# A change to a kernel

A Trainium2 kernel in Tile for eight cores. Each change is traced through the code before it is run; then its result is given, and at the end why.

## The kernel

This version passes the check below. Parts that the changes do not touch are left out, as marked.

~~~python
from contextlib import ExitStack
import numpy as np
import ml_dtypes
import concourse.bass as bass
import concourse.tile as tile
from concourse import mybir
from concourse.kernels.custom_comms.mesh import (
    tile_mesh_allgather_device,
    tile_mesh_alltoall_device,
)
F32 = mybir.dt.float32
BF16 = mybir.dt.bfloat16
FP16 = mybir.dt.float16
I32 = mybir.dt.int32
U32 = mybir.dt.uint32
AF = mybir.ActivationFunctionType
OP = mybir.AluOpType
AX = mybir.AxisListType
PSUM = bass.MemoryType.PSUM
DRAM = bass.MemoryType.DRAM
GROUPS = [list(range(8))]
N, D, H, DH = 2048, 512, 16, 32
E, I0, HID, CAP = 8, 384, 2048, 512
EPS = 1e-5
VW = 528
NACT = 12
# ... lines 27 to 35 left out
def _consts():
# ... lines 37 to 45 left out
    for cb in range(4):
# ... lines 47 to 57 left out
    ix = np.zeros((128, 16, 3))
# ... lines 59 to 69 left out
    return np.concatenate(arrs, axis=1).astype(ml_dtypes.bfloat16), off
def kernel(tc, ins, outs, dbg=None):
# ... lines 72 to 83 left out
    with (
# ... lines 85 to 90 left out
        tc.tile_pool(name="dr", bufs=1, space=DRAM) as dr,
    ):
        x0 = res.tile([128, 2, D], BF16, name="x0")
        nc.sync.dma_start(out=x0[:], in_=ins["x"][:, :].rearrange("(a p) f -> p a f", p=128))
        cp = cst.tile([128, carr.shape[1]], BF16, name="cp")
        nc.scalar.dma_start(out=cp[:], in_=cdram[:, :])
        def C(k):
            o, n = coff[k]
# ... lines 99 to 106 stand in the diff
        nc.sync.dma_start(out=adjR[:], in_=ins["adj"][bass.ds(pid * 256, 256), :].rearrange("(a p) n -> p a n", p=128))
        wout = w0.tile([128, 4, D], BF16, name="wout")
        bout = cst.tile([1, D], BF16, name="bout")
        adjC = w0.tile([128, 16, 256], BF16, name="adjC")
        gw = cst.tile([128, 4, E], BF16, name="gw")
        wr = cst.tile([128, 4, E], BF16, name="wr")
        br = cst.tile([128, E], BF16, name="br")
        wg, wu, wd = [], [], []
        wm = moe_w.enter_context(tc.sbuf_pool(name="wm", bufs=1, side="right"))
        for e in range(E):
            wg.append(wm.tile([128, 4, I0], BF16, name=f"wg{e}"))
            wu.append(wm.tile([128, 4, I0], BF16, name=f"wu{e}"))
            wd.append(wm.tile([128, 3, D], BF16, name=f"wd{e}"))
# ... lines 120 to 122 left out
        zero = cst.tile([128, 1024], BF16, name="zero")
        part = [dr.tile([N, 256], BF16, name=f"part{hf}") for hf in range(2)]
        gate_ = cst.tile([1, 2], BF16, name="gate_")
        def late_loads(after):
            with tc.manual_schedule(engines={mybir.EngineType.SP}):
# ... lines 128 to 138 left out
                nc.sync.dma_start(out=b1r[:], in_=ins["L1_ffn_b1"][0].rearrange("(h p) -> h p", p=128))
                nc.sync.dma_start(out=b2b[:], in_=ins["L1_ffn_b2"][0:1, :].to_broadcast([128, D]))
                nc.sync.dma_start(out=ohe[:], in_=eye[bass.ds(pid, 1), :].rearrange("o (p e) -> (o p) e", p=128))
                for hf in range(2):
                    nc.sync.dma_start(
                        out=part[hf][:].rearrange("(g p a) f -> p g (a f)", p=128, a=4),
                        in_=zero[:].rearrange("p (o f) -> p o f", o=1).to_broadcast([128, 4, 1024]),
# ... lines 146 to 156 stand in the diff
                self.st = sm.tile([128, 2, chunks, 6], F32, name=f"ln_st{chunks}")
                self.mv = sm.tile([128, 2, 2], F32, name="ln_mv")
                self.rs = sm.tile([128, 2], F32, name="ln_rs")
            def stats(self, a, c, src):
                nc.vector.bn_stats(out=self.st[:, a, c, :], in_=src)
            def finish(self, a, post=None):
                nc.vector.bn_aggr(out=self.mv[:, a, :], in_=self.st[:, a, :, :].rearrange("p c s -> p (c s)"))
                ve = sm.tile([128, 1], F32, name="ln_ve", bufs=4)
                nc.vector.tensor_scalar(out=ve[:], in0=self.mv[:, a, 1:2], scalar1=EPS, scalar2=None, op0=OP.add)
                nc.gpsimd.tensor_tensor(out=self.rs[:, a : a + 1], in0=ve[:], in1=mhalf[:, 0:1], op=OP.pow)
                if post is not None:
                    nc.gpsimd.tensor_tensor(out=self.rs[:, a : a + 1], in0=self.rs[:, a : a + 1], in1=post, op=OP.mult)
            def apply(self, a, src, dst):
                nc.vector.tensor_scalar(
                    out=dst, in0=src, scalar1=self.mv[:, a, 0:1], scalar2=self.rs[:, a : a + 1], op0=OP.subtract, op1=OP.mult,
                )
        def transpose_rows(src, dst, a, psp, on_act):
            pt = psp.tile([128, 4, 128], BF16, name="tp", bufs=2)
            for k in range(4):
                nc.tensor.transpose(out=pt[:, k, :], in_=src[:, k * 128 : (k + 1) * 128], identity=ident)
            if on_act:
                nc.scalar.copy(out=dst[:, :, a * 128 : (a + 1) * 128], in_=pt[:])
# ... lines 179 to 201 stand in the diff
                nc.tensor.matmul(w[:], lhsT=zero[:, 0:128], rhs=zero[:, 0:512], start=True, stop=True)
        x1 = res.tile([128, 2, D], F32, name="x1")
        x2 = res.tile([128, 2, D], F32, name="x2")
        x3 = res.tile([128, 2, D], F32, name="x3")
# ... lines 206 to 212 stand in the diff
        with tc.sbuf_pool(name="ga", bufs=1) as ga, tc.sbuf_pool(name="gq", bufs=2) as gq:
            Vall = ga.tile([128, 8, 2 * VW], BF16, name="Vall")
            FT = ga.tile([128, 8, 256], BF16, name="FT")
            R = ga.tile([128, 4, 256], BF16, name="R")
            with tc.psum_pool(name="p0", bufs=1) as p0:
                xn = ga.tile([128, 2, D], BF16, name="xn")
                xnT = ga.tile([128, 4, 256], BF16, name="xnT")
                ln = Norm(1)
# ... lines 221 to 226 stand in the diff
                nc.vector.tensor_copy(out=acs[:], in_=ac[:, 0:2])
                A1 = ga.tile([128, 4, 128], BF16, name="A1")
                A2 = ga.tile([128, 4, 128], BF16, name="A2")
                mA = C("mA").rearrange("p (k c) -> p k c", k=4)
                mDf = ga.tile([128, 4], F32, name="mDf")
                for a in range(2):
                    ln.apply(a, x0[:, a, :], xn[:, a, :])
# ... lines 234 to 238 left out
                seqT = ga.tile([128, 4, 256], BF16, name="seqT")
                for cb in range(4):
                    ps = p0.tile([128, 256], F32, name="sT", bufs=2)
                    for k in range(4):
                        nc.tensor.matmul(ps[:], lhsT=wseq[:, k, cb * 128 : (cb + 1) * 128], rhs=xnT[:, k, :], start=(k == 0), stop=(k == 3))
                    if cb % 2:
                        nc.scalar.copy(out=seqT[:, cb, :], in_=ps[:])
                    else:
# ... lines 247 to 262 stand in the diff
                    s2 = p0.tile([128, 16], F32, name="small", bufs=1)
                    for cb in range(4):
                        nc.tensor.matmul(s2[:], lhsT=seqT[:, cb, sl], rhs=A2[:, cb, 0:16], start=(cb == 0), stop=(cb == 3))
                    nc.scalar.activation(out=es[:, a, :], in_=s2[:], func=AF.Exp, scale=0.2)
                    if a == 1:
                        sq = p0.tile([128, D], F32, name="sq", bufs=2)
                        for k in range(4):
                            nc.tensor.matmul(sq[:], lhsT=xnT[:, k, sl], rhs=wseq[:, k, :], start=(k == 0), stop=(k == 3))
                        sqs.append(sq)
                    v = pay[:, a, :].rearrange("p (h c) -> p h c", h=H)
                    nc.vector.tensor_tensor(
                        out=v[:, :, 0:32], in0=sqs[a][:].rearrange("p (h c) -> p h c", h=H),
                        in1=es[:, a, :].rearrange("p (h o) -> p h o", o=1).to_broadcast([128, H, DH]), op=OP.mult,
                    )
                    nc.vector.tensor_copy(out=v[:, :, 32:33], in_=es[:, a, :].rearrange("p (h o) -> p h o", o=1))
                tile_mesh_allgather_device(
# ... lines 279 to 284 stand in the diff
                EE = ga.tile([128, 256], BF16, name="EE")
                nc.scalar.activation(out=EE[:], in_=s1[:], func=AF.Exp, scale=0.8)
# ... lines 287 to 304 stand in the diff
            with (
                tc.psum_pool(name="pa", bufs=1) as pa, tc.psum_pool(name="pz", bufs=2) as pz,
            ):
                accM = [pa.tile([128, 15 * 33], F32, name=f"accM{ib}") for ib in range(2)]
                accC = pa.tile([128, 2, 33], F32, name="accC")
                def acc(ib, h):
                    return accC[:, ib, :] if h == 15 else accM[ib][:, h * 33 : h * 33 + 33]
                def zmm(dst, m, b):
                    g, sl = m % 4, 2 * (m // 4)
                    nc.tensor.matmul(
                        dst, lhsT=FTb[32 * g : 32 * g + 32, b, :],
                        rhs=R[32 * g : 32 * g + 32, sl : sl + 2, :].rearrange("p h i -> p (h i)"), start=True, stop=True,
                    )
                def attn(Q, b, heads):
                    for ib in range(2):
                        for h in heads:
                            nc.tensor.matmul(
                                acc(ib, h), lhsT=Q[:, h, ib * 128 : (ib + 1) * 128], rhs=Vb[:, b, h * 33 : h * 33 + 33],
                                start=False, stop=(b == 15), skip_group_check=True,
                            )
                def plain(b):
                    for ib in range(2):
                        nc.tensor.matmul(
# ... lines 328 to 338 stand in the diff
                        T = gq.tile([128, NACT, 256], BF16, name="T")
                        Q = gq.tile([128, H, 256], BF16, name="Q")
                    for t in range(3):
                        if b < 16:
                            z = pz.tile([128, 4, 256], F32, name="z")
                            zf = z[:].rearrange("p h i -> p (h i)")
                            zmm(zf[:, 0:512], 2 * t, b)
                            zmm(zf[:, 512:1024], 2 * t + 1, b)
                            if t != 1:
                                c = t // 2
# ... lines 349 to 375 stand in the diff
                    v = accM[ib][:].rearrange("p (h c) -> p h c", h=15)
                    nc.vector.reciprocal(out=rc[:, 0:15], in_=v[:, :, 32])
                    nc.vector.reciprocal(out=rc[:, 15:16], in_=accC[:, ib, 32:33])
                    nc.vector.tensor_tensor(
                        out=hid[:, ib, 0:480].rearrange("p (h c) -> p h c", h=15), in0=v[:, :, 0:32],
                        in1=rc[:, 0:15].rearrange("p (h o) -> p h o", o=1).to_broadcast([128, 15, 32]), op=OP.mult,
                    )
                    nc.vector.tensor_scalar(out=hid[:, ib, 480:512], in0=accC[:, ib, 0:32], scalar1=rc[:, 15:16], scalar2=None, op0=OP.mult)
            dump("hid", hid[:])
            with tc.psum_pool(name="p1", bufs=1) as p1:
                hT = ga.tile([128, 4, 256], BF16, name="hT")
# ... lines 387 to 397 stand in the diff
                    nc.scalar.activation(out=ex, in_=o[:], func=AF.Exp)
                    nc.vector.scalar_tensor_tensor(out=ex, in0=ex, scalar=1.0, in1=xm1[:, a, :], op0=OP.min, op1=OP.add)
# ... lines 400 to 405 stand in the diff
        dump("x1", x1[:])
        w1 = late.enter_context(tc.sbuf_pool(name="w1", bufs=1))
        W1 = w1.tile([128, 4, HID], BF16, name="W1")
# ... lines 409 to 429 stand in the diff
                            y = p4.tile([128, D], F32, name="y")
                            for ic in range(3):
                                nc.tensor.matmul(y[:], lhsT=aT[:, ic, a * 128 : (a + 1) * 128], rhs=wd[e][:, ic, :], start=(ic == 0), stop=(ic == 2))
                            src = x1 if e == 0 else x2
                            nc.vector.scalar_tensor_tensor(out=x2[:, a, :], in0=y[:], scalar=cw[:, a, e : e + 1], in1=src[:, a, :], op0=OP.mult, op1=OP.add)
                    for e in range(E):
                        aT = mq.tile([128, 3, 256], BF16, name="aT")
                        for ic in range(3):
                            gu = p3.tile([128, 2, 256], F32, name="gu")
                            cs = slice(ic * 128, (ic + 1) * 128)
# ... lines 440 to 446 left out
                        if e == 4:
# ... lines 448 to 450 left out
                                    nc.tensor.matmul(dg[:, a : a + 1], lhsT=sym[:, b, a * 128 : (a + 1) * 128], rhs=C("ones")[:, 0:1], start=(b == 0), stop=(b == 15))
                            dgs = sm.tile([128, 2], F32, name="dgs")
                            nc.vector.tensor_scalar(out=dgs[:], in0=dg[:], scalar1=0.5, scalar2=1.0, op0=OP.mult, op1=OP.add)
                            nc.gpsimd.tensor_tensor(out=dinv[:], in0=dgs[:], in1=mhalf[:], op=OP.pow)
                            nc.gpsimd.tensor_scalar(out=hd[:], in0=dinv[:], scalar1=0.5, scalar2=None, op0=OP.mult)
                        if prev is not None:
                            down(*prev)
                        prev = (e, aT)
                    down(*prev)
# ... lines 460 to 506 stand in the diff
            selT = fe.tile([16, 256], BF16, name="selT")
            selA = fe.tile([16, 8, 256], BF16, name="selA")
            ohb = fe.tile([16, 2], BF16, name="ohb")
            with tc.psum_pool(name="p7", bufs=1) as p7:
                ohbb = sm.tile([1, 24], BF16, name="ohbb")
                nc.vector.memset(ohbb[:], 0.0)
                nc.vector.tensor_copy(out=ohbb[:, 8:16], in_=ohe[0:1, :])
                ohp = p7.tile([16, 2], F32, name="ohp")
                nc.tensor.matmul(ohp[:, 0:1], lhsT=ohbb[:, 8:24], rhs=C("ones")[0:1, 0:1], start=True, stop=True)
                nc.tensor.matmul(ohp[:, 1:2], lhsT=ohbb[:, 0:16], rhs=C("ones")[0:1, 0:1], start=True, stop=True)
                nc.vector.tensor_copy(out=ohb[:], in_=ohp[:])
                xT4 = fe.tile([128, 4, 256], BF16, name="xT4")
# ... lines 519 to 537 stand in the diff
            ids = fe.tile([128, 4], I32, name="ids")
            with tc.psum_pool(name="p8", bufs=1) as p8:
                se = p8.tile([128, 16, 2], F32, name="se")
                selAf = selA[:].rearrange("e r t -> e (r t)")
                for b in range(16):
# ... lines 543 to 551 stand in the diff
                nc.vector.tensor_copy(out=seb[:], in_=ses[:])
                rk = p8.tile([128, 16], F32, name="rk")
                nc.tensor.matmul(rk[:], lhsT=C("ones"), rhs=csb[:], start=True, stop=False)
# ... lines 555 to 562 stand in the diff
                nc.vector.tensor_reduce(out=sb_[:], in_=ge[:, :, 1:4], axis=AX.X, op=OP.add)
                qq = fe.tile([128, 16], F32, name="qq")
                nc.vector.scalar_tensor_tensor(out=qq[:], in0=sb_[:], scalar=-128.0, in1=slot[:], op0=OP.mult, op1=OP.add)
# ... lines 566 to 573 stand in the diff
                    in0=oh4[:].rearrange("p b (s o) -> p b s o", o=1).to_broadcast([128, 16, 4, 4]),
                    in1=ixg[:].rearrange("p b (o c) -> p b o c", o=1).to_broadcast([128, 16, 4, 4]), op=OP.mult,
                )
# ... lines 577 to 583 stand in the diff
                fi = fe.tile([128, 4], F32, name="fi")
                nc.vector.scalar_tensor_tensor(out=fi[:], in0=pis[:, :, 1], scalar=256.0, in1=pis[:, :, 0], op0=OP.mult, op1=OP.add)
                nc.vector.tensor_copy(out=idg[:], in_=fi[:])
                trow = table[:].rearrange("r (a c) -> (r a) c", a=2)
                for s in range(4):
                    nc.gpsimd.indirect_dma_start(
                        out=xg[:, s, :], out_offset=None, in_=trow,
                        in_offset=bass.IndirectOffsetOnAxis(ap=idg[:, s : s + 1].bitcast(U32), axis=0),
                    )
                em = fe.tile([128, 4], F32, name="em")
                nc.vector.tensor_scalar(out=em[:], in0=pis[:, :, 2], scalar1=-4096.0, scalar2=4096.0, op0=OP.mult, op1=OP.add)
# ... lines 595 to 643 stand in the diff
~~~

## The check

Each version is built for the chip and then run in the instruction-level simulator with its race detector on. The run must end, and the outputs must be finite and agree with the reference within bounds. A version can fail by a data race, a semaphore race, a deadlock, NaN or inf, wrong values, a read of memory that it has not written, or a refusal by the build. The simulator fills memory that was never written with NaN and refuses most reads of bytes that still belong to an earlier tile. Tile gives a tile its slot at its first write; tiles of one tag take their slots in the order in which the code first writes them, while other ready work may be reordered; a deadlock over slots is found when the kernel is built.

## Change 1, to the kernel above

~~~diff
--- before.py
+++ after.py
@@ -99,8 +99,8 @@
             return cp[:, o : o + n]
         ident = C("ident")
         a12 = cst.tile([32, 2], BF16, name="a12")
-        nc.gpsimd.dma_start(out=a12[:, 0:1], in_=ins["L0_gnn_a1"][:].rearrange("(d o) -> d o", o=1))
-        nc.gpsimd.dma_start(out=a12[:, 1:2], in_=ins["L0_gnn_a2"][:].rearrange("(d o) -> d o", o=1))
+        nc.scalar.dma_start(out=a12[:, 0:1], in_=ins["L0_gnn_a1"][:].rearrange("(d o) -> d o", o=1))
+        nc.scalar.dma_start(out=a12[:, 1:2], in_=ins["L0_gnn_a2"][:].rearrange("(d o) -> d o", o=1))
         wseq = w0.tile([128, 4, D], BF16, name="wseq")
         nc.sync.dma_start(out=wseq[:], in_=ins["L0_gnn_W_seq"][:, :].rearrange("(k p) n -> p k n", p=128))
         adjR = w0.tile([128, 2, N], BF16, name="adjR")
@@ -146,11 +146,14 @@
                     )
         mhalf = cst.tile([128, 2], F32, name="mhalf")
         nc.gpsimd.memset(mhalf[:], -0.5)
-        nc.gpsimd.memset(zero[:], 0.0)
+        nc.vector.memset(zero[:, 0:512], 0.0)
         iota8 = cst.tile([128, 8], F32, name="iota8")
-        nc.gpsimd.iota(iota8[:], pattern=[[1, 8]], base=0, channel_multiplier=0, allow_small_or_imprecise_dtypes=True)
-        iotaS = cst.tile([128, CAP], FP16, name="iotaS")
-        nc.gpsimd.iota(iotaS[:], pattern=[[1, CAP]], base=1, channel_multiplier=0, allow_small_or_imprecise_dtypes=True)
+        iotaS = cst.tile([128, 128], FP16, name="iotaS")
+        def late_consts():
+            nc.gpsimd.memset(zero[:, 512:1024], 0.0)
+            nc.gpsimd.iota(iota8[:], pattern=[[1, 8]], base=0, channel_multiplier=0, allow_small_or_imprecise_dtypes=True)
+            nc.gpsimd.iota(iotaS[:], pattern=[[1, 128]], base=1, channel_multiplier=0, allow_small_or_imprecise_dtypes=True)
+            nc.gpsimd.tensor_scalar(out=xm1[:], in0=x0[:], scalar1=-1.0, scalar2=None, op0=OP.add)
         class Norm:
             def __init__(self, chunks):
                 self.chunks = chunks
@@ -179,23 +182,31 @@
             else:
                 nc.vector.tensor_copy(out=dst[:, :, a * 128 : (a + 1) * 128], in_=pt[:])
         def top2(lg, sel, wt):
-            v8 = sm.tile([128, 8], F32, name="t2_v")
-            ix = sm.tile([128, 8], U32, name="t2_i")
-            ixf = sm.tile([128, 2], F32, name="t2_f")
-            ex = sm.tile([128, 8], F32, name="t2_e")
-            nm = sm.tile([128, 1], F32, name="t2_n")
-            ssum = sm.tile([128, 1], F32, name="t2_s")
-            nc.vector.max(out=v8[:], in_=lg)
-            nc.vector.max_index(out=ix[:], in_max=v8[:], in_values=lg)
-            nc.vector.tensor_scalar(out=nm[:], in0=v8[:, 0:1], scalar1=-1.0, scalar2=None, op0=OP.mult)
-            nc.scalar.activation(out=ex[:], in_=lg, func=AF.Exp, bias=nm[:])
-            nc.vector.tensor_copy(out=ixf[:], in_=ix[:, 0:2])
-            nc.vector.tensor_scalar(out=sel, in0=iota8[:], scalar1=ixf[:, 0:1], scalar2=None, op0=OP.is_equal)
-            nc.vector.scalar_tensor_tensor(out=sel, in0=iota8[:], scalar=ixf[:, 1:2], in1=sel, op0=OP.is_equal, op1=OP.add)
-            nc.vector.tensor_tensor(out=ex[:], in0=ex[:], in1=sel, op=OP.mult)
-            nc.vector.tensor_reduce(out=ssum[:], in_=ex[:], axis=AX.X, op=OP.add)
-            nc.vector.reciprocal(out=ssum[:], in_=ssum[:])
-            nc.vector.tensor_scalar(out=wt, in0=ex[:], scalar1=ssum[:, 0:1], scalar2=None, op0=OP.mult)
+            v8 = sm.tile([128, 2, 8], F32, name="t2_v")
+            ix = sm.tile([128, 2, 8], U32, name="t2_i")
+            ixf = sm.tile([128, 2, 2], F32, name="t2_f")
+            d = sm.tile([128, 2, 1], F32, name="t2_d")
+            g = sm.tile([128, 2, 2], F32, name="t2_g")
+            oh = sm.tile([128, 2, 2, 8], F32, name="t2_o")
+            for a in range(2):
+                nc.vector.max(out=v8[:, a, :], in_=lg[:, a, :])
+            for a in range(2):
+                nc.vector.max_index(out=ix[:, a, :], in_max=v8[:, a, :], in_values=lg[:, a, :])
+            nc.vector.tensor_tensor(out=d[:], in0=v8[:, :, 1:2], in1=v8[:, :, 0:1], op=OP.subtract)
+            nc.scalar.activation(out=g[:, :, 1:2], in_=d[:], func=AF.Exp)
+            nc.vector.tensor_copy(out=ixf[:], in_=ix[:, :, 0:2])
+            for j in range(2):
+                nc.vector.tensor_tensor(
+                    out=oh[:, :, j, :], in0=iota8[:].rearrange("p (o e) -> p o e", o=1).to_broadcast([128, 2, 8]),
+                    in1=ixf[:, :, j : j + 1].to_broadcast([128, 2, 8]), op=OP.is_equal,
+                )
+            nc.vector.tensor_scalar(out=g[:, :, 0:1], in0=g[:, :, 1:2], scalar1=1.0, scalar2=None, op0=OP.add)
+            if sel is not None:
+                nc.vector.tensor_tensor(out=sel, in0=oh[:, :, 0, :], in1=oh[:, :, 1, :], op=OP.add)
+            nc.vector.reciprocal(out=g[:, :, 0:1], in_=g[:, :, 0:1])
+            nc.vector.tensor_tensor(out=oh[:, :, 1, :], in0=oh[:, :, 1, :], in1=g[:, :, 1:2].to_broadcast([128, 2, 8]), op=OP.mult)
+            nc.vector.tensor_tensor(out=oh[:, :, 1, :], in0=oh[:, :, 1, :], in1=oh[:, :, 0, :], op=OP.add)
+            nc.vector.tensor_tensor(out=wt, in0=oh[:, :, 1, :], in1=g[:, :, 0:1].to_broadcast([128, 2, 8]), op=OP.mult)
         def warm(psp, n, tag="warm", bufs=1):
             w = psp.tile([128, 512], F32, name=tag, bufs=bufs)
             for _ in range(n):
@@ -206,7 +217,6 @@
         adjT = res.tile([128, 16, 256], BF16, name="adjT")
         dinv = res.tile([128, 2], F32, name="dinv")
         xm1 = x2
-        nc.gpsimd.tensor_scalar(out=xm1[:], in0=x0[:], scalar1=-1.0, scalar2=None, op0=OP.add)
         moT = late.enter_context(tc.sbuf_pool(name="moT", bufs=1))
         sym = moT.tile([128, 16, 256], BF16, name="sym")
         late.enter_context(tc.manual_schedule(engines={mybir.EngineType.PE, mybir.EngineType.DVE, mybir.EngineType.Activation}))
@@ -221,6 +231,7 @@
                 for a in range(2):
                     ln.stats(a, 0, x0[:, a, :])
                     ln.finish(a)
+                warm(p0, 24, "sq", 2)
                 ac = p0.tile([128, 16], F32, name="small", bufs=1)
                 nc.tensor.matmul(ac[:, 0:2], lhsT=C("rep")[0:32, :], rhs=a12[:], start=True, stop=True)
                 acs = ga.tile([128, 2], F32, name="acs")
@@ -247,16 +258,16 @@
                         nc.vector.tensor_copy(out=seqT[:, cb, :], in_=ps[:])
                 pay = ga.tile([128, 2, VW], BF16, name="pay")
                 es = ga.tile([128, 2, H], F32, name="es")
+                s2T = p0.tile([128, 256], F32, name="sT", bufs=2)
+                for cb in range(4):
+                    nc.tensor.matmul(s2T[:], lhsT=A2[:, cb, :], rhs=seqT[:, cb, :], start=(cb == 0), stop=(cb == 3))
+                FTo = ga.tile([128, 256], BF16, name="FTo")
+                nc.scalar.activation(out=FTo[:], in_=s2T[:], func=AF.Exp, scale=0.8)
                 sqs = []
                 sq = p0.tile([128, D], F32, name="sq", bufs=2)
                 for k in range(4):
                     nc.tensor.matmul(sq[:], lhsT=xnT[:, k, 0:128], rhs=wseq[:, k, :], start=(k == 0), stop=(k == 3))
                 sqs.append(sq)
-                s2T = p0.tile([128, 256], F32, name="sT", bufs=2)
-                for cb in range(4):
-                    nc.tensor.matmul(s2T[:], lhsT=A2[:, cb, :], rhs=seqT[:, cb, :], start=(cb == 0), stop=(cb == 3))
-                FTo = ga.tile([128, 256], BF16, name="FTo")
-                nc.scalar.activation(out=FTo[:], in_=s2T[:], func=AF.Exp, scale=0.8)
                 tile_mesh_allgather_device(tc, FT[:], FTo[:], "R p f -> S p R f", replica_groups=GROUPS)
                 for a in range(2):
                     sl = slice(a * 128, (a + 1) * 128)
@@ -279,6 +290,7 @@
                     tc, Vall[:], pay[:].rearrange("p a c -> p (a c)"), "R p f -> S p R f", replica_groups=GROUPS
                 )
                 late_loads(Vall[0:1, 0, 0:2])
+                late_consts()
                 s1 = p0.tile([128, 256], F32, name="sT", bufs=2)
                 for cb in range(4):
                     nc.tensor.matmul(s1[:], lhsT=A1[:, cb, :], rhs=seqT[:, cb, :], start=(cb == 0), stop=(cb == 3))
@@ -287,18 +299,18 @@
                 for q in range(4):
                     nc.vector.tensor_scalar(out=R[:, q, :], in0=EE[:], scalar1=mDf[:, q : q + 1], scalar2=None, op0=OP.mult)
                 for q in range(8):
-                    pt = p0.tile([128, 2, 256], BF16, name="adt", bufs=1)
+                    pt = p0.tile([128, 4, 128], BF16, name="tp", bufs=2)
                     for bb in range(2):
                         b = q * 2 + bb
                         for a in range(2):
-                            nc.tensor.transpose(out=pt[:, bb, a * 128 : (a + 1) * 128], in_=adjR[:, a, b * 128 : (b + 1) * 128], identity=ident)
+                            nc.tensor.transpose(out=pt[:, 2 * bb + a, :], in_=adjR[:, a, b * 128 : (b + 1) * 128], identity=ident)
+                    dst = adjT[:, 2 * q : 2 * q + 2, :].rearrange("p b i -> p (b i)")
+                    src = pt[:].rearrange("p k i -> p (k i)")
                     if q % 2:
-                        nc.scalar.copy(out=adjT[:, 2 * q : 2 * q + 2, :], in_=pt[:])
+                        nc.scalar.copy(out=dst, in_=src)
                     else:
-                        nc.vector.tensor_copy(out=adjT[:, 2 * q : 2 * q + 2, :], in_=pt[:])
-                warm(p0, 14, "sq", 2)
-            for q in range(8):
-                nc.gpsimd.tensor_tensor(out=sym[:, 2 * q : 2 * q + 2, :], in0=adjC[:, 2 * q : 2 * q + 2, :], in1=adjT[:, 2 * q : 2 * q + 2, :], op=OP.add)
+                        nc.vector.tensor_copy(out=dst, in_=src)
+                warm(p0, 6, "sq", 2)
             Vb = Vall[:].rearrange("p r (a c) -> p (r a) c", a=2)
             FTb = FT[:].rearrange("p r (a c) -> p (r a) c", a=2)
             hid = ga.tile([128, 2, D], BF16, name="hid")
@@ -328,11 +340,14 @@
                             accM[ib][:, 0 : NACT * 33], lhsT=adjT[:, b, ib * 128 : (ib + 1) * 128], rhs=Vb[:, b, 0 : NACT * 33],
                             start=False, stop=False, skip_group_check=True,
                         )
-                def mul(Q, T, b, t):
-                    nc.vector.tensor_tensor(
+                def mul(eng, Q, T, b, t):
+                    eng.tensor_tensor(
                         out=Q[:, 4 * t : 4 * t + 4, :], in0=T[:, 4 * t : 4 * t + 4, :],
                         in1=adjT[:, b : b + 1, :].to_broadcast([128, 4, 256]), op=OP.mult,
                     )
+                for ib in range(2):
+                    nc.tensor.matmul(accM[ib][:], lhsT=zero[:, 0:128], rhs=zero[:, 0 : 15 * 33], start=True, stop=False, skip_group_check=True)
+                nc.tensor.matmul(accC[:].rearrange("p a c -> p (a c)"), lhsT=zero[:, 0:128], rhs=zero[:, 0:66], start=True, stop=False, skip_group_check=True)
                 prev = None
                 for b in range(17):
                     if b < 16:
@@ -349,27 +364,28 @@
                                 zc = pz.tile([128, 2, 256], F32, name="zc", bufs=1)
                                 zmm(zc[:].rearrange("p h i -> p (h i)"), 6 + c, b)
                             nc.scalar.activation(out=T[:, 4 * t : 4 * t + 4, :], in_=z[:], func=AF.Relu)
+                            if t == 0:
+                                mul(nc.gpsimd, Q, T, b, 0)
                             if t != 1:
                                 nc.vector.scalar_tensor_tensor(
                                     out=Q[:, 12 + 2 * c : 14 + 2 * c, :], in0=zc[:], scalar=1.0,
                                     in1=adjT[:, b : b + 1, :].to_broadcast([128, 2, 256]), op0=OP.max, op1=OP.mult,
                                 )
                         if t == 0 and prev is not None:
-                            mul(prev[0], prev[1], b - 1, 2)
-                        if t > 0 and b < 16:
-                            mul(Q, T, b, t - 1)
-                        if b == 0 and t == 2:
-                            for ib in range(2):
-                                nc.tensor.matmul(accM[ib][:], lhsT=zero[:, 0:128], rhs=Vb[:, 0, 0 : 15 * 33], start=True, stop=False, skip_group_check=True)
-                            nc.tensor.matmul(accC[:].rearrange("p a c -> p (a c)"), lhsT=zero[:, 0:128], rhs=Vb[:, 0, 0:66], start=True, stop=False, skip_group_check=True)
+                            mul(nc.vector, prev[0], prev[1], b - 1, 2)
+                        if t == 1 and b >= 4:
+                            for q in ((b - 4,) if b < 14 else (2 * b - 18, 2 * b - 17)):
+                                nc.vector.tensor_tensor(out=sym[:, q, :], in0=adjC[:, q, :], in1=adjT[:, q, :], op=OP.add)
+                        if t == 2 and b < 16:
+                            mul(nc.vector, Q, T, b, 1)
                         if prev is not None:
                             if t == 0:
                                 plain(b - 1)
                                 attn(prev[0], b - 1, (12, 13, 14, 15))
                             elif t == 1:
-                                attn(prev[0], b - 1, (0, 1, 2, 3, 4, 5))
+                                attn(prev[0], b - 1, (4, 5, 6, 7, 0, 1))
                             else:
-                                attn(prev[0], b - 1, (6, 7, 8, 9, 10, 11))
+                                attn(prev[0], b - 1, (2, 3, 8, 9, 10, 11))
                     prev = (Q, T) if b < 16 else None
                 for ib in range(2):
                     rc = sm.tile([128, 16], F32, name="rc")
@@ -387,11 +403,14 @@
                 xn2 = ga.tile([128, 2, D], BF16, name="xn2")
                 xT = moT.tile([128, 4, 256], BF16, name="xT")
                 ln = Norm(1)
+                os_ = [p1.tile([128, D], F32, name="o", bufs=2) for _ in range(2)]
+                warm(p1, 6)
+                for a in range(2):
+                    nc.tensor.matmul(os_[a][:], lhsT=C("ones")[0:1, :], rhs=bout[:], start=True, stop=False)
                 for a in range(2):
                     transpose_rows(hid[:, a, :], hT, a, p1, True)
                 for a in range(2):
-                    o = p1.tile([128, D], F32, name="o", bufs=2)
-                    nc.tensor.matmul(o[:], lhsT=C("ones")[0:1, :], rhs=bout[:], start=True, stop=False)
+                    o = os_[a]
                     for k in range(4):
                         nc.tensor.matmul(o[:], lhsT=hT[:, k, a * 128 : (a + 1) * 128], rhs=wout[:, k, :], start=False, stop=(k == 3))
                     ex = x3[:, a, :]
@@ -400,6 +419,7 @@
                     nc.vector.scalar_tensor_tensor(out=x1[:, a, :], in0=o[:], scalar=0.0, in1=ex, op0=OP.max, op1=OP.add)
                     ln.stats(a, 0, x1[:, a, :])
                     ln.finish(a)
+                warm(p1, 16)
                 for a in range(2):
                     ln.apply(a, x1[:, a, :], xn2[:, a, :])
                     transpose_rows(xn2[:, a, :], xT, a, p1, True)
@@ -409,21 +429,20 @@
         nc.sync.dma_start(out=W1[:], in_=ins["L1_ffn_W1"][0].rearrange("(k p) n -> p k n", p=128))
         W2 = w1.tile([128, 16, D], BF16, name="W2")
         nc.sync.dma_start(out=W2[:], in_=ins["L1_ffn_W2"][0].rearrange("(k p) n -> p k n", p=128))
-        U = w1.tile([128, 2, 8, D], BF16, name="U")
-        u = w1.tile([128, 2, 2, 256], BF16, name="u")
+        U = [w1.tile([128, 8, D], BF16, name=f"U{hf}") for hf in range(2)]
+        u = [w1.tile([128, 2, 256], BF16, name=f"u{hf}") for hf in range(2)]
         hd = w1.tile([128, 2], F32, name="hd")
         with tc.sbuf_pool(name="mq", bufs=3) as mq:
             cw = mq.tile([128, 2, E], F32, name="cw", bufs=1)
             with tc.psum_pool(name="p3", bufs=4) as p3, tc.psum_pool(name="p4", bufs=2) as p4:
                 with tc.psum_pool(name="p2", bufs=1) as p2:
+                    pl = p2.tile([128, 2, E], F32, name="pl", bufs=1)
                     for a in range(2):
-                        pl = p2.tile([128, E], F32, name="pl", bufs=1)
                         for k in range(4):
-                            nc.tensor.matmul(pl[:], lhsT=xT[:, k, a * 128 : (a + 1) * 128], rhs=gw[:, k, :], start=(k == 0), stop=(k == 3))
-                        lg = sm.tile([128, E], F32, name="lg")
-                        nc.vector.tensor_copy(out=lg[:], in_=pl[:])
-                        sl_ = sm.tile([128, E], F32, name="sel")
-                        top2(lg[:], sl_[:], cw[:, a, :])
+                            nc.tensor.matmul(pl[:, a, :], lhsT=xT[:, k, a * 128 : (a + 1) * 128], rhs=gw[:, k, :], start=(k == 0), stop=(k == 3))
+                    lg = sm.tile([128, 2, E], F32, name="lg")
+                    nc.vector.tensor_copy(out=lg[:], in_=pl[:])
+                    top2(lg[:], None, cw[:])
                     prev = None
                     def down(e, aT):
                         for a in range(2):
@@ -460,47 +479,49 @@
         moe_w.close()
         dump("x2", x2[:])
         fe = late.enter_context(tc.sbuf_pool(name="fe", bufs=1))
-        Zg = fe.tile([128, 2, 8, D], BF16, name="Zg")
-        zt = fe.tile([128, 2, 2, 256], BF16, name="zt")
+        Zg = [fe.tile([128, 8, D], BF16, name=f"Zg{hf}") for hf in range(2)]
+        zt = [fe.tile([128, 2, 256], BF16, name=f"zt{hf}") for hf in range(2)]
         ln = Norm(1)
         for a in range(2):
             ln.stats(a, 0, x2[:, a, :])
             ln.finish(a, post=dinv[:, a : a + 1])
         for hf in range(2):
             for a in range(2):
-                ln.apply(a, x2[:, a, hf * 256 : (hf + 1) * 256], u[:, hf, a, :])
-            tile_mesh_allgather_device(tc, U[:, hf], u[:, hf].rearrange("p a c -> p (a c)"), "R p f -> S p R f", replica_groups=GROUPS)
+                ln.apply(a, x2[:, a, hf * 256 : (hf + 1) * 256], u[hf][:, a, :])
+            tile_mesh_allgather_device(tc, U[hf][:], u[hf][:].rearrange("p a c -> p (a c)"), "R p f -> S p R f", replica_groups=GROUPS)
         ln3 = Norm(2)
         with tc.psum_pool(name="p6", bufs=1) as p6:
-            zps = [p6.tile([128, 2, 256], F32, name=f"zp{hf}") for hf in range(2)]
-            warm(p6, 10)
+            zps = [p6.tile([128, 512], F32, name=f"zp{i}") for i in range(4)]
+            yps = [p6.tile([128, 512], F32, name=f"yp{i}") for i in range(4)]
+            for _ in range(14):
+                nc.tensor.matmul(yps[3][:], lhsT=zero[:, 0:128], rhs=zero[:, 0:512], start=True, stop=True)
             for hf in range(2):
-                Ub = U[:, hf].rearrange("p r (a c) -> p (r a) c", a=2)
-                zp = zps[hf]
-                for a in range(2):
-                    nc.tensor.matmul(zp[:, a, :], lhsT=C("two"), rhs=u[:, hf, a, :], start=True, stop=False)
+                Ub = U[hf][:].rearrange("p r (a c) -> p (r a) c", a=2)
+                for a in range(2):
+                    zp = zps[2 * hf + a][:, 0:256]
+                    nc.tensor.matmul(zp, lhsT=C("two"), rhs=u[hf][:, a, :], start=True, stop=False)
                     for b in range(16):
-                        nc.tensor.matmul(zp[:, a, :], lhsT=sym[:, b, a * 128 : (a + 1) * 128], rhs=Ub[:, b, :], start=False, stop=(b == 15))
+                        nc.tensor.matmul(zp, lhsT=sym[:, b, a * 128 : (a + 1) * 128], rhs=Ub[:, b, :], start=False, stop=(b == 15))
                     if a:
-                        nc.scalar.activation(out=zt[:, hf, a, :], in_=zp[:, a, :], func=AF.Copy, scale=hd[:, a : a + 1])
+                        nc.scalar.activation(out=zt[hf][:, a, :], in_=zp, func=AF.Copy, scale=hd[:, a : a + 1])
                     else:
-                        nc.vector.tensor_scalar(out=zt[:, hf, a, :], in0=zp[:, a, :], scalar1=hd[:, a : a + 1], scalar2=None, op0=OP.mult)
-                tile_mesh_allgather_device(tc, Zg[:, hf], zt[:, hf].rearrange("p a c -> p (a c)"), "R p f -> S p R f", replica_groups=GROUPS)
+                        nc.vector.tensor_scalar(out=zt[hf][:, a, :], in0=zp, scalar1=hd[:, a : a + 1], scalar2=None, op0=OP.mult)
+                tile_mesh_allgather_device(tc, Zg[hf][:], zt[hf][:].rearrange("p a c -> p (a c)"), "R p f -> S p R f", replica_groups=GROUPS)
             for hf in range(2):
-                Zb = Zg[:, hf].rearrange("p r (a c) -> p (r a) c", a=2)
-                yp = p6.tile([128, 2, 256], F32, name=f"yp{hf}")
-                for a in range(2):
+                Zb = Zg[hf][:].rearrange("p r (a c) -> p (r a) c", a=2)
+                for a in range(2):
+                    yp = yps[2 * hf + a][:, 0:256]
                     for b in range(16):
-                        nc.tensor.matmul(yp[:, a, :], lhsT=adjT[:, b, a * 128 : (a + 1) * 128], rhs=Zb[:, b, :], start=(b == 0), stop=(b == 15))
+                        nc.tensor.matmul(yp, lhsT=adjT[:, b, a * 128 : (a + 1) * 128], rhs=Zb[:, b, :], start=(b == 0), stop=(b == 15))
                     cs = slice(hf * 256, (hf + 1) * 256)
-                    nc.vector.tensor_tensor(out=x3[:, a, cs], in0=yp[:, a, :], in1=x2[:, a, cs], op=OP.add)
+                    nc.vector.tensor_tensor(out=x3[:, a, cs], in0=yp, in1=x2[:, a, cs], op=OP.add)
                     ln3.stats(a, hf, x3[:, a, cs])
+                    if hf:
+                        ln3.finish(a)
         dump("x3", x3[:])
         if True:
             row = fe.tile([128, 2, D], BF16, name="row")
             table = dr.tile([8 * 128, 2 * D], BF16, name="table")
-            for a in range(2):
-                ln3.finish(a)
             for a in range(2):
                 ln3.apply(a, x3[:, a, :], row[:, a, :])
             tile_mesh_allgather_device(tc, table[:], row[:].rearrange("p a c -> p (a c)"), "R p f -> S (R p) f", replica_groups=GROUPS)
@@ -519,19 +540,25 @@
                 for a in range(2):
                     transpose_rows(row[:, a, :], xT4, a, p7, a == 1)
                 st_ = p7.tile([16, 256], F32, name="st_")
-                sw = fe.tile([128, 2, 16], F32, name="sw")
                 swb = fe.tile([128, 2, 16], BF16, name="swb")
-                for a in range(2):
-                    pl = p7.tile([128, E], F32, name="pl7", bufs=2)
+                pl = p7.tile([128, 2, E], F32, name="pl7", bufs=1)
+                for a in range(2):
                     for k in range(4):
-                        nc.tensor.matmul(pl[:], lhsT=xT4[:, k, a * 128 : (a + 1) * 128], rhs=wr[:, k, :], start=(k == 0), stop=(k == 3))
-                    lg = sm.tile([128, E], F32, name="lg")
-                    nc.vector.tensor_tensor(out=lg[:], in0=pl[:], in1=br[:], op=OP.add)
-                    top2(lg[:], sw[:, a, 0:8], sw[:, a, 8:16])
-                    nc.vector.tensor_copy(out=swb[:, a, :], in_=sw[:, a, :])
+                        nc.tensor.matmul(pl[:, a, :], lhsT=xT4[:, k, a * 128 : (a + 1) * 128], rhs=wr[:, k, :], start=(k == 0), stop=(k == 3))
+                lg = sm.tile([128, 2, E], F32, name="lg")
+                nc.vector.tensor_tensor(out=lg[:], in0=pl[:], in1=br[:].rearrange("p (o e) -> p o e", o=1).to_broadcast([128, 2, E]), op=OP.add)
+                top2(lg[:], swb[:, :, 0:8], swb[:, :, 8:16])
+                warm(p7, 4)
+                for a in range(2):
                     nc.tensor.matmul(st_[:, a * 128 : (a + 1) * 128], lhsT=swb[:, a, :], rhs=ident, start=True, stop=True)
                 nc.vector.tensor_copy(out=selT[:], in_=st_[:])
             tile_mesh_allgather_device(tc, selA[:], selT[:], "R e t -> S e R t", replica_groups=GROUPS)
+            ixg = fe.tile([128, 16, 4], F32, name="ixg")
+            nc.vector.tensor_copy(out=ixg[:, :, 0:3], in_=C("ix").rearrange("p (b c) -> p b c", c=3))
+            csx = fe.tile([128, 17], F32, name="csx")
+            nc.vector.memset(csx[:, 0:1], 0.0)
+            ge = fe.tile([128, 16, 5], F32, name="ge")
+            nc.vector.memset(ge[:, :, 0:1], 1.0)
             xg = fe.tile([128, 4, D], BF16, name="xg")
             gate = fe.tile([128, 4], F32, name="gate")
             idg = fe.tile([128, 4], I32, name="idg")
@@ -543,9 +570,7 @@
                     nc.tensor.matmul(se[:, b, :], lhsT=selAf[:, b * 128 : (b + 1) * 128], rhs=ohb[:], start=True, stop=True)
                 ses = fe.tile([128, 16], F32, name="ses")
                 seb = fe.tile([128, 16], BF16, name="seb")
-                csx = fe.tile([128, 17], F32, name="csx")
                 csb = fe.tile([128, 16], BF16, name="csb")
-                nc.vector.memset(csx[:, 0:1], 0.0)
                 nc.vector.tensor_copy(out=ses[:], in_=se[:, :, 0])
                 nc.vector.tensor_tensor_scan(out=csx[:, 1:17], data0=ses[:], data1=ses[:], initial=0.0, op0=OP.add, op1=OP.bypass)
                 nc.vector.tensor_copy(out=csb[:], in_=csx[:, 0:16])
@@ -555,8 +580,6 @@
                 nc.tensor.matmul(rk[:], lhsT=C("tri"), rhs=seb[:], start=False, stop=True)
                 slot = fe.tile([128, 16], F32, name="slot")
                 nc.vector.scalar_tensor_tensor(out=slot[:], in0=rk[:], scalar=1.0, in1=ses[:], op0=OP.add, op1=OP.mult)
-                ge = fe.tile([128, 16, 5], F32, name="ge")
-                nc.vector.memset(ge[:, :, 0:1], 1.0)
                 for k in range(1, 5):
                     nc.vector.tensor_scalar(out=ge[:, :, k : k + 1], in0=slot[:].rearrange("p (b o) -> p b o", o=1), scalar1=128.0 * k, scalar2=None, op0=OP.is_gt)
                 sb_ = fe.tile([128, 16], F32, name="sb_")
@@ -566,8 +589,6 @@
                 oh4 = fe.tile([128, 16, 4], F32, name="oh4")
                 nc.vector.tensor_tensor(out=oh4[:], in0=ge[:, :, 0:4], in1=ge[:, :, 1:5], op=OP.subtract)
                 vals = fe.tile([128, 16, 4, 4], BF16, name="vals")
-                ixg = fe.tile([128, 16, 4], F32, name="ixg")
-                nc.vector.tensor_copy(out=ixg[:, :, 0:3], in_=C("ix").rearrange("p (b c) -> p b c", c=3))
                 nc.vector.tensor_copy(out=ixg[:, :, 3:4], in_=se[:, :, 1:2])
                 nc.vector.tensor_tensor(
                     out=vals[:].rearrange("p b s c -> p b s c"),
@@ -577,7 +598,8 @@
                 S = fe.tile([128, 16, 128], BF16, name="S")
                 pi = p8.tile([128, 16], F32, name="pi")
                 for b in range(16):
-                    nc.vector.tensor_scalar(out=S[:, b, :], in0=iotaS[:, 0:128], scalar1=qq[:, b : b + 1], scalar2=None, op0=OP.is_equal)
+                    eng = nc.gpsimd if b in (2, 5, 8, 11, 14) else nc.vector
+                    eng.tensor_scalar(out=S[:, b, :], in0=iotaS[:], scalar1=qq[:, b : b + 1], scalar2=None, op0=OP.is_equal)
                     nc.tensor.matmul(pi[:], lhsT=S[:, b, :], rhs=vals[:, b, :, :].rearrange("p s c -> p (s c)"), start=(b == 0), stop=(b == 15))
                 pis = fe.tile([128, 4, 4], F32, name="pis")
                 nc.vector.tensor_copy(out=pis[:].rearrange("p s c -> p (s c)"), in_=pi[:])
@@ -595,49 +617,66 @@
                 nc.vector.tensor_tensor(out=em[:], in0=em[:], in1=fi[:], op=OP.add)
                 nc.vector.tensor_copy(out=ids[:], in_=em[:])
                 nc.vector.tensor_copy(out=gate[:], in_=pis[:, :, 3])
-            xgT = fe.tile([128, 4, 512], BF16, name="xgT")
-            hTt = fe.tile([128, 16, 512], BF16, name="hTt")
+            xgT = [fe.tile([128, 4, 256], BF16, name=f"xgT{h}") for h in range(2)]
+            hTt = [fe.tile([128, 16, 256], BF16, name=f"hTt{h}") for h in range(2)]
             yo = fe.tile([128, 2, 4, 256], BF16, name="yo")
-            fin = fe.tile([128, 2, 2, 256], BF16, name="fin")
+            fin = [fe.tile([128, 2, 256], BF16, name=f"fin{hf}") for hf in range(2)]
             back, finA = U, Zg
-            with tc.psum_pool(name="p9", bufs=2) as p9:
-                b1T = p9.tile([128, 16], BF16, name="b1T", bufs=1)
+            with tc.psum_pool(name="p9", bufs=1) as p9:
+                b1T = p9.tile([128, 16], BF16, name="b1T")
                 nc.tensor.transpose(out=b1T[:], in_=b1r[:], identity=ident[0:16, 0:16])
                 b1s = fe.tile([128, 16], F32, name="b1s")
                 nc.vector.tensor_copy(out=b1s[:], in_=b1T[:])
                 bg = fe.tile([128, 4, D], F32, name="bg")
-                warm(p9, 12, "ph", 2)
-                for s in range(4):
-                    transpose_rows(xg[:, s, :], xgT, s, p9, s % 2 == 1)
+                warm(p9, 14, "ph", 3)
+                for h in range(2):
+                    for s in range(2):
+                        transpose_rows(xg[:, 2 * h + s, :], xgT[h], s, p9, s == 1)
+                    for hb in range(16):
+                        ph = p9.tile([128, 512], F32, name="ph", bufs=3)
+                        for k in range(4):
+                            nc.tensor.matmul(ph[:, 0:256], lhsT=W1[:, k, hb * 128 : (hb + 1) * 128], rhs=xgT[h][:, k, :], start=(k == 0), stop=(k == 3))
+                        nc.scalar.activation(out=hTt[h][:, hb, :], in_=ph[:, 0:256], func=AF.Gelu, bias=b1s[:, hb : hb + 1])
                 for s in range(4):
                     nc.vector.tensor_scalar(out=bg[:, s, :], in0=b2b[:], scalar1=gate[:, s : s + 1], scalar2=None, op0=OP.mult)
-                for hb in range(16):
-                    ph = p9.tile([128, 512], F32, name="ph")
-                    for k in range(4):
-                        nc.tensor.matmul(ph[:], lhsT=W1[:, k, hb * 128 : (hb + 1) * 128], rhs=xgT[:, k, :], start=(k == 0), stop=(k == 3))
-                    nc.scalar.activation(out=hTt[:, hb, :], in_=ph[:], func=AF.Gelu, bias=b1s[:, hb : hb + 1])
-                for hf in range(2):
+                last = {}
+                def w2(hf, s):
                     cs = slice(hf * 256, (hf + 1) * 256)
-                    for s in range(4):
-                        py = p9.tile([128, 256], F32, name="py", bufs=2)
-                        for hb in range(16):
-                            nc.tensor.matmul(py[:], lhsT=hTt[:, hb, s * 128 : (s + 1) * 128], rhs=W2[:, hb, cs], start=(hb == 0), stop=(hb == 15))
-                        nc.vector.scalar_tensor_tensor(out=yo[:, hf, s, :], in0=py[:], scalar=gate[:, s : s + 1], in1=bg[:, s, cs], op0=OP.mult, op1=OP.add)
-                        nc.gpsimd.indirect_dma_start(
-                            out=part[hf][:], out_offset=bass.IndirectOffsetOnAxis(ap=ids[:, s : s + 1].bitcast(U32), axis=0),
-                            in_=yo[:, hf, s, :], in_offset=None, bounds_check=N - 1, oob_is_err=False,
-                        )
-                    tile_mesh_alltoall_device(tc, back[:, hf], part[hf][:].rearrange("(q a) f -> q (a f)", a=2), "R (S p) f -> S p R f", replica_groups=GROUPS)
-            with tc.psum_pool(name="p10", bufs=2) as p10:
-                for hf in range(2):
-                    cs = slice(hf * 256, (hf + 1) * 256)
-                    pf_ = p10.tile([128, 512], F32, name="pf_")
+                    py = p9.tile([128, 512], F32, name="ph", bufs=3)[:, 0:256]
+                    for hb in range(16):
+                        nc.tensor.matmul(py, lhsT=hTt[s // 2][:, hb, s % 2 * 128 : s % 2 * 128 + 128], rhs=W2[:, hb, cs], start=(hb == 0), stop=(hb == 15))
+                    nc.vector.scalar_tensor_tensor(out=yo[:, hf, s, :], in0=py, scalar=gate[:, s : s + 1], in1=bg[:, s, cs], op0=OP.mult, op1=OP.add)
+                    i = nc.gpsimd.indirect_dma_start(
+                        out=part[hf][:], out_offset=bass.IndirectOffsetOnAxis(ap=ids[:, s : s + 1].bitcast(U32), axis=0),
+                        in_=yo[:, hf, s, :], in_offset=None, bounds_check=N - 1, oob_is_err=False,
+                    ).ins
+                    for j in last.get(hf, []):
+                        tc.declare_no_dep(i, j, reason="the slots name distinct rows")
+                    last.setdefault(hf, []).append(i)
+                def exchange(hf):
+                    tile_mesh_alltoall_device(tc, back[hf][:], part[hf][:].rearrange("(q a) f -> q (a f)", a=2), "R (S p) f -> S p R f", replica_groups=GROUPS)
+                def total(hf, a):
+                    pf_ = p9.tile([128, 512], F32, name="pf_", bufs=2)[:, 0:256]
                     for r in range(8):
-                        nc.tensor.matmul(pf_[:], lhsT=ident, rhs=back[:, hf, r, :], start=(r == 0), stop=(r == 7))
-                    nc.vector.tensor_tensor(out=fin[:, hf], in0=pf_[:].rearrange("p (a c) -> p a c", a=2), in1=x3[:, :, cs], op=OP.add)
-                    tile_mesh_allgather_device(tc, finA[:, hf], fin[:, hf].rearrange("p a c -> p (a c)"), "R p f -> S p R f", replica_groups=GROUPS)
-                for hf in range(2):
-                    cs = slice(hf * 256, (hf + 1) * 256)
-                    nc.sync.dma_start(
-                        out=out[:, cs].rearrange("(r a p) f -> p r a f", a=2, p=128), in_=finA[:, hf].rearrange("p r (a c) -> p r a c", a=2)
-                    )
+                        nc.tensor.matmul(pf_, lhsT=ident, rhs=back[hf][:, r, a * 256 : (a + 1) * 256], start=(r == 0), stop=(r == 7))
+                    nc.vector.tensor_tensor(out=fin[hf][:, a, :], in0=pf_, in1=x3[:, a, hf * 256 : (hf + 1) * 256], op=OP.add)
+                for s in range(4):
+                    w2(0, s)
+                w2(1, 0)
+                exchange(0)
+                for s in range(1, 4):
+                    w2(1, s)
+                total(0, 0)
+                total(0, 1)
+                tile_mesh_allgather_device(tc, finA[0][:], fin[0][:].rearrange("p a c -> p (a c)"), "R p f -> S p R f", replica_groups=GROUPS)
+                exchange(1)
+                nc.sync.dma_start(
+                    out=out[:, 0:256].rearrange("(r a p) f -> p r a f", a=2, p=128), in_=finA[0][:].rearrange("p r (a c) -> p r a c", a=2)
+                )
+                ov = out[:, 256:512].rearrange("(r a p) f -> a p r f", a=2, p=128)
+                fv = [fe.tile([128, 8, 256], BF16, name=f"finB{a}") for a in range(2)]
+                for a in range(2):
+                    total(1, a)
+                    tile_mesh_allgather_device(tc, fv[a][:], fin[1][:, a, :], "R p f -> S p R f", replica_groups=GROUPS)
+                for a in range(2):
+                    nc.sync.dma_start(out=ov[a], in_=fv[a][:])
~~~

### Trace

1. The diff, hunk by hunk.
 - a12 loads: moved from the gpsimd queue to the scalar queue.
 - Constants: `zero[:]` memset is split. Columns 0:512 go to `nc.vector`; 512:1024, `iota8`, `iotaS` (now [128,128]) and `xm1` go into `late_consts()`.
 - `top2`: both halves handled in [128,2,·] tiles, new `sm` tags t2_d, t2_g, t2_o.
 - `xm1` op removed from its old place.
 - p0: warm 24 on tag "sq", s2T/FTo moved ahead of sq, `late_consts()` after `late_loads(...)`, tag "adt" replaced by "tp", warm 14 becomes 6, sym adds removed.
 - Attention: `mul` gains an engine, the accM/accC opening matmuls move ahead of the loop with rhs `zero`, sym adds enter the loop, heads are reordered.
 - p1: `os_` allocated early, two warms.
 - U, u, Zg, zt, fin, xgT, hTt split into lists.
 - p2: one pl for both halves.
 - p6: zps and yps, four tiles each.
 - p7: one pl7, warm 4. ixg, csx, ge set-up hoisted. S partly on gpsimd.
 - p9: W1 by halves, w2/exchange/total, `declare_no_dep`, last gather split into finB.

2. a12 queue. The destinations and the matmul reader with `rhs=a12[:]` are unchanged. The transfers are plain float copies if the input is BF16; setup_float32 might hold fp32 data. Would the scalar queue then have to cast, which the Trainium skill's DMA page allows only from GpSimd? Neighbouring loads such as `wseq` (BF16) from an input on `nc.sync` and `x0` on `nc.sync` show inputs reach BF16 tiles without a cast. Closed by those lines.

3. PSUM totals, at 8 banks.
 - p0: tp 2, sq 2, sT 2, small 1 = 7.
 - pa/pz: accM 2, accC 1, z two tiles of 4 KiB = 4, zc 1 = 8.
 - p1: tp 2, o 2, warm 1 = 5 printed.
 - p6: 4 + 4 = 8.
 - p7: ohp, st_, pl7, warm 1 each, tp 2 = 6.
 - p9: b1T 1, ph 3, tp 2, pf_ 2 = 8.
 - All fit.

4. Slots of "sq": warm 24 takes slot 0, the a=0 sq slot 1, the a=1 sq slot 0, warm 6 slot 1 after the DVE multiply of a=0 has read it. That reader precedes in code, so no cycle forms. `os_` takes both "o" slots once; the later loop only reuses them.

5. `zero`. Who reads it, and which columns are written by then? Warm and the accM/accC openers read `zero[:, 0:128]` and at most `zero[:, 0:512]`. The vector memset `zero[:, 0:512]` stands before all of them. These close.

6. One reader takes all 1024 columns, inside `late_loads`: `in_=zero[:].rearrange("p (o f) -> p o f", o=1).to_broadcast([128, 4, 1024])`, into `part[hf]`. Earlier the whole tile had been memset by gpsimd before that call. Now the call sites read `late_loads(Vall[0:1, 0, 0:2])` and, on the next line, `late_consts()`, where `nc.gpsimd.memset(zero[:, 512:1024], 0.0)` stands.

7. Could Tile still run that memset first? Dependencies come from trace order: the DMA access is traced first, the memset second, over overlapping bytes. The edge is write-after-read, so the memset waits for the DMA's completion. Ready work may be reordered, but not across this edge. Could an unseen line fill the columns? `zero` is created at the line just above `part`, with the opening lines of `late_loads` unseen between; the diff puts the upper half into `late_consts` as a new line, and no printed line writes 512:1024 earlier.

8. Numbers: with pattern `(g p a) f -> p g (a f)`, a=4, f=256, columns 512:1024 become rows with a=2 and a=3. Half the rows of both `part` tiles receive bytes nobody wrote, for g=0, g=1, g=2 and g=3 alike. `cst` is an early pool, so the bytes are the simulator's NaN fill. Rows the scatter does not name keep it; the exchange carries it to `back`, and `rhs=back[hf][:, r, ...]` against `ident` sums it into `fin`. So it also matters to the output.

9. The remaining constants. `iota8`, `iotaS` and `xm1` are written in `late_consts()` and first read in top2, the S loop and p1, all traced later. `xm1 = x2` is bound before the call, and x2 is first overwritten by `down`. These close.

10. Attention. `mul(nc.gpsimd, Q, T, b, 0)` uses SBUF operands only, so the ban on GpSimd in PSUM is kept. The sym index is b-4 for b=4..13 (0..9), then 10,11 at b=14, 12,13 at b=15, 14,15 at b=16: all sixteen, once each. Heads (12..15), (4,5,6,7,0,1), (2,3,8..11) cover 0..15. The openers carry `start=True` with zero weights, once per bank, before any `start=False`; by the Trainium skill's PSUM page this clears the bank's bits and then sets those of the written columns. Closed.

11. top2: with e = exp(v1 - v0), g0 = 1/(1+e), and wt = (oh0 + oh1·e)·g0, the softmax over two. `swb` receives both outputs in full before the transpose. Closed.

12. p6: the fill matmuls on yps[3] finish in PE order before its `start=(b == 0)` matmul. hf=1 runs `ln3.finish(a)` after both chunks' stats. Closed.

13. Tail: `declare_no_dep` removes order between scatters of one hf. Slots name distinct rows if ids are distinct, and empty slots gain 4096, past `bounds_check=N - 1`. The exchange still follows the scatters. It remains a possible race only if ids repeat, and it comes much later. finB adds 2 × 8 × 256 × 2 = 8192 bytes per partition; the total cannot be formed from the printed lines.

14. Ranking: step 6 is certain on every schedule and falls at `late_loads`, before any tail concern. The DMA reads columns 512:1024 of `zero` that have never been written; the NaN in `part` and in the output is its consequence. The forecast is a failure by a read of unwritten memory, with NaN as the nearest other description.

Verdict before the run: it reads memory that it has not written, or goes out of bounds (chance of passing: 4 in 100).

### Result

The version read memory that it had not written, or went out of bounds.

~~~text
concourse.bass_interp.WorkerFailure: Worker process crashed during simulation: 1 (exit code 1), 2 (exit code 1), 3 (exit code 1), 4 (exit code 1), 5 (exit code 1), 6 (exit code 1), 7 (exit code 1), 8 (exit code 1)
Worker 1 raised RuntimeError: Attempt to read data for sbuf tensor zero_162 (id: 44) accessed memory that's partially uninitialized
(The other workers' errors are in this exception's `raised`, and on stderr.)
~~~

## Trying a fix

Step 6 found it: the message's partially uninitialized `zero_162` is `zero`, whose columns 512:1024 `late_loads` reads before `late_consts()` fills them. Worker 1 is merely the core quoted. The repair needs that memset traced before the read; swapping the calls supplies it and keeps the deferral.

~~~diff
--- before.py
+++ after.py
@@ -290,6 +290,6 @@
                     tc, Vall[:], pay[:].rearrange("p a c -> p (a c)"), "R p f -> S p R f", replica_groups=GROUPS
                 )
+                late_consts()
                 late_loads(Vall[0:1, 0, 0:2])
-                late_consts()
                 s1 = p0.tile([128, 256], F32, name="sT", bufs=2)
                 for cb in range(4):
~~~

The vector memset covers columns 0:512 and the gpsimd memset 512:1024, so the DMA into `part` waits for both. `late_consts()` uses nothing that `late_loads` loads, and the swap adds no tile. The build already passed. What remains is that the simulation stopped early: the undeclared order between scatters, the split exchanges and the `finB` gathers may still hide a race. Chance of passing: 82 in 100.

The patched version passed the check.

The run confirms that the upper half of `zero` now gets its value before `late_loads` reads it; the patched version was not run on a chip. This cures the fault. The DMAs into `part` now wait for the gpsimd memset, a wait the data needs, and in code order the constants still come after the allgather of `Vall`. Moving only the `zero[:, 512:1024]` memset ahead of `late_loads` would also serve. No hunk was tested alone.

## Why change 1 failed

The deciding rule is that Tile takes dependencies in the order in which the code records accesses, so a write recorded after a read can only wait for it; the check refuses the unwritten read. Before the change, `nc.gpsimd.memset(zero[:], 0.0)` stood ahead of the call.

A chip could be harmed: whatever bytes SBUF held would reach half the rows of each `part`, and rows the scatter does not name are summed through `back` into `fin`. Not run.

The trace in hindsight. Steps 6 and 7 decided it, and step 8's count of rows holds. The run ended at the read itself, so the NaN that steps 8 and 14 follow into `part` and the output was not reached. Step 7 relied partly on the left-out opening lines of `late_loads`; the message, together with the patch that passes, bears out that they do not fill the upper half. Step 2 inferred the input types from neighbouring loads; the patched version keeps those lines and passes. Step 13's doubt about `declare_no_dep` also stands in the patched version, whose run reported no race there; whether ids could repeat for other inputs is not shown.

To carry over. When an initialising memset is split and part of it moves into a later helper, list every reader of any byte that the moved part writes, including reads inside other helper functions, and check that each such read is recorded after the moved write, or after another write of those bytes.
